# A change to a kernel

A Trainium2 kernel in Tile for eight cores. Each change is traced through the code before it is run; then its result is given, and at the end why.

## The inputs

From the reference program:

~~~python
kernel_name = 'mk_cond_seq_d2_seqx_r4_deab61'
~~~

The reference program's inputs, by name, type and shape, before any split over the cores:

~~~text
x: bfloat16 [128, 64, 288]
cond_1152: bfloat16 [128, 288]
L0_cond_w_mod: bfloat16 [288, 1728]
L0_cond_b_mod: bfloat16 [1728]
L0_cond_w_qkv: bfloat16 [288, 864]
L0_cond_b_qkv: bfloat16 [864]
L0_cond_g_q: bfloat16 [18]
L0_cond_g_k: bfloat16 [18]
L0_cond_w_proj: bfloat16 [288, 288]
L0_cond_b_proj: bfloat16 [288]
L0_cond_w1: bfloat16 [288, 1152]
L0_cond_b1: bfloat16 [1152]
L0_cond_w2: bfloat16 [1152, 288]
L0_cond_b2: bfloat16 [288]
L1_cond_W_qkv: bfloat16 [288, 864]
L1_cond_b_qkv: bfloat16 [864]
L1_cond_W_proj: bfloat16 [288, 288]
L1_cond_b_proj: bfloat16 [288]
L1_cond_W_fc1: bfloat16 [288, 1152]
L1_cond_b_fc1: bfloat16 [1152]
L1_cond_W_fc2: bfloat16 [1152, 288]
L1_cond_b_fc2: bfloat16 [288]
L1_cond_W_ada: bfloat16 [288, 1728]
L1_cond_b_ada: bfloat16 [1728]
~~~

## The kernel

This version passes the check below.

~~~python
import contextlib
import heapq
import numpy as np
import ml_dtypes
import concourse.bass as bass
import concourse.tile as tile
from concourse import mybir
BF = mybir.dt.bfloat16
F32 = mybir.dt.float32
ACT = mybir.ActivationFunctionType
ALU = mybir.AluOpType
AX = mybir.AxisListType
NT = 8
H = 288
EPS = 1e-6
EXPSET = "natural_log_exp_and_others"
GELUSET = "gelu_apprx_tanh_and_others"
HOP = 0.13
MLP_LAG = 3.0
def input_shard_spec():
    ax = ("core_a", "core_b", "hbm")
    return {"x": (ax, None, None), "cond_1152": (ax, None)}
class Tok:
    def __init__(self, pool):
        self.pool, self.idx, self.left = pool, None, 0
    def __call__(self):
        return self.pool.bufs[self.idx]
class Pool:
    def __init__(self, bufs):
        self.bufs, self.free = bufs, list(range(len(bufs)))
    def tok(self):
        return Tok(self)
class Op:
    __slots__ = ("eng", "dur", "lat", "fn", "deps", "toks", "alloc", "tab", "prio", "seq", "end", "ndep", "succ",
                 "rt", "nbytes", "grp")
class Sched:
    def __init__(self):
        self.ops, self.lastw, self.readers = [], {}, {}
    def add(self, eng, dur, fn, r=(), w=(), tab=None, prio=0.0, nbytes=0, grp=None):
        o = Op()
        o.eng, o.dur, o.fn, o.tab, o.prio, o.seq = eng, dur, fn, tab, prio, len(self.ops)
        o.nbytes, o.grp = nbytes, grp
        o.lat = HOP
        o.deps, o.toks, o.alloc, o.succ, o.end = set(), [], [], [], None
        for key in list(r) + list(w):
            if isinstance(key, Tok):
                if key not in o.toks:
                    o.toks.append(key)
                    if key.left == 0:
                        o.alloc.append(key)
                    key.left += 1
        for key in r:
            if key in self.lastw:
                o.deps.add(self.lastw[key])
            self.readers.setdefault(key, []).append(o)
        for key in w:
            if key in self.lastw:
                o.deps.add(self.lastw[key])
            for p in self.readers.get(key, ()):
                if p is not o:
                    o.deps.add(p)
            self.lastw[key], self.readers[key] = o, []
        self.ops.append(o)
        return o
    def run(self):
        for o in self.ops:
            o.ndep = len(o.deps)
            o.rt = 0.0
            for d in o.deps:
                d.succ.append(o)
        engs = sorted({o.eng for o in self.ops})
        ready = {e: [] for e in engs}
        free_at = {e: 0.0 for e in engs}
        pend = []
        events = [0.0]
        for o in self.ops:
            if o.ndep == 0:
                heapq.heappush(pend, (0.0, o.seq, o))
        table, dmafree, frees, left = "E", 0.0, [], len(self.ops)
        gelu_left = {}
        for o in self.ops:
            if o.grp is not None:
                gelu_left[o.grp] = gelu_left.get(o.grp, 0) + 1
        cur = None
        order, now = [], 0.0
        while left:
            while pend and pend[0][0] <= now + 1e-9:
                o = heapq.heappop(pend)[2]
                ready[o.eng].append(o)
            while frees and frees[0][0] <= now + 1e-9:
                k = heapq.heappop(frees)[2]
                k.pool.free.append(k.idx)
            prog = False
            for e in engs:
                if free_at[e] > now + 1e-9 or not ready[e]:
                    continue
                best = None
                for o in ready[e]:
                    need = {}
                    for k in o.alloc:
                        need[k.pool] = need.get(k.pool, 0) + 1
                    if any(len(p.free) < n for p, n in need.items()):
                        continue
                    key = o.prio
                    if o.tab and o.tab != table:
                        if o.tab == "E" and cur is not None and gelu_left.get(cur, 0) > 0:
                            key += 2.0
                            if now - o.rt < 4.0:
                                continue
                        elif now - o.rt < 0.8:
                            continue
                        else:
                            key += 0.5
                    if best is None or (key, o.seq) < best[0]:
                        best = ((key, o.seq), o)
                if best is None:
                    continue
                o = best[1]
                ready[e].remove(o)
                start = now
                if o.tab and o.tab != table:
                    table = o.tab
                    start += 1.3
                    order.append(table)
                if o.grp is not None:
                    cur = o.grp
                    gelu_left[cur] -= 1
                for k in o.alloc:
                    k.idx = k.pool.free.pop(0)
                order.append(o)
                fin = start + o.dur
                free_at[e] = fin
                if o.nbytes:
                    dmafree = max(dmafree, fin + 0.9) + o.nbytes / 330e3
                    fin = dmafree + 1.0
                o.end = fin
                heapq.heappush(events, free_at[e])
                for k in o.toks:
                    k.left -= 1
                    if k.left == 0:
                        heapq.heappush(frees, (fin + HOP, len(order) * 8 + o.toks.index(k), k))
                        heapq.heappush(events, fin + HOP)
                for s in o.succ:
                    s.ndep -= 1
                    s.rt = max(s.rt, fin + o.lat)
                    if s.ndep == 0:
                        heapq.heappush(pend, (s.rt, s.seq, s))
                        heapq.heappush(events, s.rt)
                        if s.tab:
                            for dt in (0.8, 4.0):
                                heapq.heappush(events, s.rt + dt)
                left -= 1
                prog = True
            if not prog:
                while events and events[0] <= now + 1e-9:
                    heapq.heappop(events)
                if not events:
                    raise RuntimeError("schedule deadlock: " + str([(o.eng, o.seq, o.prio) for e in engs for o in ready[e]]))
                now = heapq.heappop(events)
        self.total = max(o.end for o in self.ops)
        return order
def kernel(tc, ins, outs):
    nc = tc.nc
    PE, V, A, G, SP = nc.tensor, nc.vector, nc.scalar, nc.gpsimd, nc.sync
    ident_d = nc.inline_tensor(np.eye(128, dtype=ml_dtypes.bfloat16), name="ident_c")
    oh_d = nc.inline_tensor(np.repeat(np.eye(16, dtype=ml_dtypes.bfloat16), 64, axis=1), name="onehot_c")
    def lay(L, names):
        return {k: ins[f"L{L}_cond_{n}"] for k, n in zip(
            ("w_mod", "b_mod", "w_qkv", "b_qkv", "w_proj", "b_proj", "w1", "b1", "w2", "b2"), names)}
    D = [lay(0, ("w_mod", "b_mod", "w_qkv", "b_qkv", "w_proj", "b_proj", "w1", "b1", "w2", "b2")),
         lay(1, ("W_ada", "b_ada", "W_qkv", "b_qkv", "W_proj", "b_proj", "W_fc1", "b_fc1", "W_fc2", "b_fc2"))]
    NQ = [864, 1312]
    def tmm(n): return max(n * 0.000513, 0.03) + 0.002
    def tv(n): return (64 + n) / 960.0
    def ta(n): return (100 + n) / 1200.0
    def tg(n): return 0.1 + n * 0.0021
    sc = Sched()
    add = sc.add
    with contextlib.ExitStack() as es:
        cst = es.enter_context(tc.tile_pool(name="cst", bufs=1))
        dr = es.enter_context(tc.tile_pool(name="dr", bufs=1, space=bass.MemoryType.DRAM))
        ps = es.enter_context(tc.tile_pool(name="ps", bufs=1, space=bass.MemoryType.PSUM))
        es.enter_context(tc.manual_schedule())
        def mkpool(name, shape, dt, n):
            return Pool([cst.tile(shape, dt, name=f"{name}{i}") for i in range(n)])
        S = ps.tile([128, 4, 512], F32, name="S")
        pmm = Pool([ps.tile([128, 512], F32, name=f"mm{i}") for i in range(4)])
        pS1, pS2 = Pool([S]), Pool([S])
        ident = cst.tile([128, 128], BF, name="ident")
        x_sb = cst.tile([128, NT, H], BF, name="x_sb")
        xo = cst.tile([128, NT, H], BF, name="xo")
        cT = cst.tile([97, 3, 16], BF, name="cT")
        zT = [cst.tile([112, 3, NT, 128], BF, name=f"zT{i}") for i in range(2)]
        ones0 = cst.tile([128, 128], BF, name="ones0")
        gcol = cst.tile([128, 2], BF, name="gcol")
        gk = cst.tile([128, 1], F32, name="gk")
        mhalf = cst.tile([128, 1], F32, name="mhalf")
        sT = cst.tile([97, 3, 16], BF, name="sT")
        sil = cst.tile([96, 3, 16], F32, name="sil")
        wmod = cst.tile([97, 3, 1728], BF, name="wmod")
        stg = cst.tile([112, 3, 864], BF, name="stg")
        W = [dict(qkv=cst.tile([112, 3, NQ[L]], BF, name=f"wqkv{L}"),
                  proj=cst.tile([97, 3, H], BF, name=f"wproj{L}"),
                  w1=cst.tile([112, 3, 1152], BF, name=f"w1{L}"),
                  w2=cst.tile([128, 9, H], BF, name=f"w2{L}"),
                  b2=cst.tile([128, H], BF, name=f"b2{L}")) for L in range(2)]
        scX = [[cst.tile([96, 3, 16, 64], BF, name=f"scx{L}{i}") for i in range(2)] for L in range(2)]
        gt = [cst.tile([128, NT, 576], BF, name=f"gt{L}") for L in range(2)]
        gd = [dr.tile([16, 576], BF, name=f"gd{L}") for L in range(2)]
        p_s6 = mkpool("s6", [128, 6], F32, 4)
        p_mv = mkpool("mv", [128, 2], F32, 6)
        p_rs = mkpool("rs", [128, 1], F32, 6)
        p_z = mkpool("z", [128, H], BF, 4)
        p_qk = mkpool("qk", [128, 2, H], F32, 3)
        p_sq = mkpool("sq", [128, 2, H], BF, 2)
        p_ss = mkpool("ss", [128, 32], F32, 3)
        p_qn = mkpool("qn", [128, 2, 16, 32], BF, 3)
        p_vv = mkpool("vv", [128, 16, 19], BF, 5)
        p_oT = mkpool("oT", [97, 3, 128], BF, 3)
        p_q = mkpool("qT", [128, 4, 128], BF, 4)
        p_k = mkpool("kT", [128, 4, 128], BF, 4)
        p_m = mkpool("m", [128, 16], BF, 3)
        p_mT = mkpool("mT", [16, 128], BF, 3)
        p_at = mkpool("at", [128, 4, 4, 64], BF, 3)
        p_rc = mkpool("rc", [128, 16], F32, 3)
        p_on = mkpool("on", [128, H], BF, 3)
        p_rt = mkpool("rt", [128, H], BF, 3)
        p_hT = mkpool("hT", [128, 9, 256], BF, 3)
        p_gs = mkpool("gs", [16, 576], BF, 1)
        p_scs = mkpool("scs", [96, 3, 16], BF, 2)
        p_sh = mkpool("sh", [96, 3, 112], BF, 2)
        p_wsm = mkpool("wsm", [112, 32], F32, 2)
        p_ev = mkpool("every", [128, 8, 2 * H], BF, 2)
        A.preload_act_table_set(EXPSET)
        def dma(q, out, in_, w, nbytes, r=(), prio=-50.0):
            eng = {"SP": SP, "ACT": A}[q]
            add(q, 0.56 if q == "SP" else 0.1, lambda: eng.dma_start(out=out, in_=in_), r=r, w=w, nbytes=nbytes, prio=prio)
        def load_mod(L, q, prio):
            for k in range(3):
                dma(q, wmod[0:96, k, :], D[L]["w_mod"][96 * k:96 * k + 96, :], [("wmod", k)], 96 * 3456, prio=prio)
            dma(q, wmod[96:97, 2, :], D[L]["b_mod"][:].unsqueeze(0), [("wmod", 3)], 3456, prio=prio)
        def load_rest(L, q, prio):
            w, d = W[L], D[L]
            dma(q, w["proj"][0:96, :, :], d["w_proj"][:, :].rearrange("(k f) n -> f k n", k=3), [("proj", L)], 170000, prio=prio)
            dma(q, w["proj"][96:97, 2, :], d["b_proj"][:].unsqueeze(0), [("projb", L)], 600, prio=prio)
            dma(q, w["w1"][0:96, :, :], d["w1"][:, :].rearrange("(k f) n -> f k n", k=3), [("w1", L)], 663000, prio=prio)
            dma(q, w["w1"][96:112, 2, :], d["b1"][:].partition_broadcast(16), [("w1b", L)], 40000, prio=prio)
            dma(q, w["w2"][:, :, :], d["w2"][:, :].rearrange("(k f) n -> f k n", k=9), [("w2", L)], 663000, prio=prio)
            dma(q, w["b2"][0:1, :], d["b2"][:].unsqueeze(0), [("b2", L)], 600, prio=prio)
        for k in range(3):
            dma("ACT", cT[0:96, k, :], ins["cond_1152"][:, 96 * k:96 * k + 96].rearrange("b f -> f b"), [("cT", k)], 10000, prio=-60)
        load_mod(0, "SP", -59)
        xv = ins["x"][:].rearrange("(t b) n d -> (b n) t d", b=2)
        dma("ACT", x_sb[:, 0:2, :], xv[:, 0:2, :], [("x", 0), ("x", 1)], 147000, prio=-58)
        dma("ACT", ident[:], ident_d[:], ["ident"], 32768, prio=-57)
        dma("ACT", W[0]["qkv"][0:96, :, :], D[0]["w_qkv"][:, :].rearrange("(k f) n -> f k n", k=3), [("wq0", k) for k in range(3)], 498000, prio=-57)
        dma("ACT", W[0]["qkv"][96:112, 2, :], D[0]["b_qkv"][:].partition_broadcast(16), [("wq0", 3)], 28000, prio=-57)
        dma("SP", x_sb[:, 2:8, :], xv[:, 2:8, :], [("x", t) for t in range(2, 8)], 442000, prio=-55)
        for i in range(2):
            dma("ACT", zT[i][96:112, 2, :, :], oh_d[:].rearrange("b (t p) -> b t p", t=NT), [("oh", i)], 32768, prio=-56)
        add("DVE", 0.1, lambda: V.memset(gcol[:], 1.0), w=["gcol"], prio=-60)
        for j in range(4):
            for ci, nm in enumerate(("L0_cond_g_q", "L0_cond_g_k")):
                dma("SP", gcol[32 * j:32 * j + 18, ci:ci + 1], ins[nm][:].unsqueeze(1), [("gcol", j, ci)], 100, r=["gcol"], prio=-54)
        add("DVE", 0.1, lambda: V.tensor_tensor(gk[:], gcol[:, 0:1], gcol[:, 1:2], ALU.mult),
            r=[("gcol", j, ci) for j in range(4) for ci in range(2)], w=["gk"], prio=-20)
        for L in range(2):
            add("Pool", 0.3, lambda L=L: G.memset(W[L]["b2"][:], 0.0), w=[("b2", L)], prio=-60)
        load_rest(0, "SP", -50)
        add("Pool", 2.0, lambda: G.memset(W[1]["qkv"][:, 0:2, 0:1024], 0.0), w=[("wq1", 0), ("wq1", 1)], prio=-30)
        add("Pool", 1.0, lambda: G.memset(W[1]["qkv"][:, 2, 0:1024], 0.0), w=[("wq1", 2)], prio=-30)
        dma("SP", stg[0:96, :, :], D[1]["w_qkv"][:, :].rearrange("(k f) n -> f k n", k=3), ["stg"], 498000, prio=-45)
        dma("SP", stg[96:112, 2, :], D[1]["b_qkv"][:].partition_broadcast(16), ["stgb"], 28000, prio=-45)
        for k in range(3):
            rr = 112 if k == 2 else 96
            def f(k=k, rr=rr):
                G.tensor_copy(W[1]["qkv"][0:rr, k, 0:1024].rearrange("f (h e) -> f h e", e=32)[:, :, 0:18],
                              stg[0:rr, k, 0:576].rearrange("f (h e) -> f h e", e=18))
            add("Pool", 1.3, f, r=["stg", "stgb"], w=[("wq1", k)], prio=4.0)
            def f(k=k, rr=rr):
                G.tensor_copy(W[1]["qkv"][0:rr, k, 1024:1312], stg[0:rr, k, 576:864])
            add("Pool", 0.7, f, r=["stg", "stgb"], w=[("wq1v", k)], prio=4.0)
        add("DVE", 0.1, lambda: V.memset(W[1]["qkv"][96:112, 2, 512 + 18:1024:32], 1.0), w=[("wq1", 2)], prio=4.0)
        def zero_ones():
            V.memset(ones0[:], 0.0)
            V.memset(ones0[0:1, :], 1.0)
            V.memset(mhalf[:], -0.5)
            V.memset(sT[96:97, :, :], 1.0)
        add("DVE", 0.4, zero_ones, w=["ones0", "mhalf", "sT1"], prio=-60)
        for i in range(3):
            def f(i=i):
                G.memset(p_qn.bufs[i][:], 0.0)
                G.memset(p_qn.bufs[i][:, 1, :, 18:19], 1.0)
            add("Pool", 1.2, f, w=["init_qn"], prio=-59)
        for i in range(5):
            add("Pool", 0.2, lambda i=i: G.memset(p_vv.bufs[i][:, :, 18:19], 1.0), w=["init_vv"], prio=-58)
        for i in range(3):
            add("Pool", 0.2, lambda i=i: G.memset(p_oT.bufs[i][96:97, 2, :], 1.0), w=["init_oT"], prio=-58)
        for i in range(2):
            add("Pool", 0.4, lambda i=i: G.memset(p_sh.bufs[i][:], 0.0), w=["init_sh"], prio=-59)
        cks = [("cT", k) for k in range(3)]
        add("ACT", 0.15, lambda: A.activation(sil[:], cT[0:96], ACT.Exp, scale=-1.0), r=cks, w=["sil"], tab="E", prio=-40)
        add("DVE", 0.12, lambda: V.tensor_scalar(sil[:], sil[:], 1.0, None, ALU.add), w=["sil"], prio=-40)
        add("DVE", 0.12, lambda: V.reciprocal(sil[:], sil[:]), w=["sil"], prio=-40)
        add("DVE", 0.12, lambda: V.tensor_tensor(sT[0:96], cT[0:96], sil[:], ALU.mult), r=cks + ["sil", "sT1"], w=["sT"], prio=-40)
        w0 = W[0]["qkv"]
        for k in range(3):
            r = 112 if k == 2 else 96
            v4 = w0[0:r, k, 0:576].rearrange("f (h e) -> f h e", e=18)
            sm = p_wsm.tok()
            rk = [("wq0", k)] + ([("wq0", 3)] if k == 2 else [])
            add("DVE", tv(576), lambda r=r, v4=v4, sm=sm: V.tensor_reduce(sm()[0:r], v4, axis=AX.X, op=ALU.add), r=rk, w=[sm], prio=-35)
            add("DVE", 0.1, lambda r=r, sm=sm: V.tensor_scalar(sm()[0:r], sm()[0:r], 1.0 / 18.0, None, ALU.mult), w=[sm], prio=-35)
            add("DVE", tv(576), lambda r=r, v4=v4, sm=sm: V.tensor_tensor(
                v4, v4, sm()[0:r].unsqueeze(2).to_broadcast([r, 32, 18]), ALU.subtract), r=[sm], w=rk, prio=-35)
        def emit_mod(L, prio):
            w = W[L]
            wm = [("wmod", k) for k in range(4)]
            for i in range(2):
                pt = pmm.tok()
                def f(pt=pt, i=i):
                    p = pt()[0:96, 0:96].rearrange("p (v c b) -> p v c b", v=2, c=3)
                    for v in range(2):
                        vec = 3 * i + v
                        for c in range(3):
                            for k in range(3):
                                r = 97 if k == 2 else 96
                                PE.matmul(p[:, v, c, :], wmod[0:r, k, vec * H + 96 * c: vec * H + 96 * c + 96],
                                          sT[0:r, k, :], start=(k == 0), stop=(k == 2))
                add("PE", 18 * 0.05, f, r=wm + ["sT"], w=[pt], prio=prio + i)
                scs, sh = p_scs.tok(), p_sh.tok()
                add("DVE", 0.12, lambda pt=pt, scs=scs: V.tensor_scalar(
                    scs()[:], pt()[0:96, 48:96].rearrange("p (c b) -> p c b", c=3), 1.0, None, ALU.add), r=[pt], w=[scs], prio=prio + i)
                add("DVE", 0.12, lambda pt=pt, sh=sh: V.tensor_copy(
                    sh()[:, :, 96:112], pt()[0:96, 0:48].rearrange("p (c b) -> p c b", c=3)), r=[pt, "init_sh"], w=[sh], prio=prio + i)
                eng, ee = ("DVE", V) if L == 0 and i == 0 else ("Pool", G)
                for k in range(3):
                    add(eng, 1.1 if eng == "DVE" else 1.9, lambda scs=scs, i=i, k=k, ee=ee: ee.tensor_copy(
                        scX[L][i][:, k], scs()[:, k].unsqueeze(2).to_broadcast([96, 16, 64])), r=[scs], w=[("scx", L, i)], prio=prio + i)
                wt = w["qkv"] if i == 0 else w["w1"]
                if i == 0:
                    chunks = [(0, 432), (432, 432)] if L == 0 else [(0, 512), (512, 512), (1024, 288)]
                    rk = [(f"wq{L}", k) for k in range(4)] + [("wq1v", k) for k in range(3)]
                else:
                    chunks = [(0, 384), (384, 384), (768, 384)]
                    rk = [("w1", L), ("w1b", L)]
                for ci, (c0, n) in enumerate(chunks):
                    p2 = pmm.tok()
                    def f(p2=p2, sh=sh, c0=c0, n=n, wt=wt):
                        for k in range(3):
                            PE.matmul(p2()[0:112, 0:n], sh()[:, k, :], wt[0:96, k, c0:c0 + n], start=(k == 0), stop=(k == 2))
                    add("PE", 3 * tmm(n), f, r=[sh] + rk, w=[p2], prio=prio + i)
                    add("DVE", tv(n), lambda p2=p2, c0=c0, n=n, wt=wt: V.tensor_tensor(
                        wt[96:112, 2, c0:c0 + n], p2()[96:112, 0:n], wt[96:112, 2, c0:c0 + n], ALU.add),
                        r=[p2], w=[("wrow", L, i, ci)], prio=prio + i)
            gs = p_gs.tok()
            for i, vec in enumerate((2, 5)):
                pg = pmm.tok()
                def f(pg=pg, vec=vec):
                    for k in range(3):
                        r = 97 if k == 2 else 96
                        PE.matmul(pg()[0:16, 0:H], sT[0:r, k, :], wmod[0:r, k, vec * H:vec * H + H], start=(k == 0), stop=(k == 2))
                add("PE", 3 * tmm(H), f, r=wm + ["sT"], w=[pg], prio=prio)
                add("ACT", ta(H), lambda pg=pg, i=i, gs=gs: A.copy(gs()[:, i * H:(i + 1) * H], pg()[0:16, 0:H]), r=[pg], w=[gs], prio=prio)
            add("SP", 0.56, lambda gs=gs: SP.dma_start(out=gd[L][:], in_=gs()[:]), r=[gs], w=[("gd", L)], nbytes=20000, prio=prio)
            for b in range(2):
                src = gd[L][:].rearrange("(t b) n -> b t n", b=2)[b]
                dma("SP", gt[L][64 * b:64 * b + 64, :, :], src.partition_broadcast(64), [("gt", L, b)], 590000, r=[("gd", L)], prio=prio)
        def ln(L, i, t, prio):
            xs = x_sb[:, t, :]
            s6, mv, rs, z, tz = p_s6.tok(), p_mv.tok(), p_rs.tok(), p_z.tok(), pmm.tok()
            add("DVE", 0.37, lambda: V.bn_stats(s6()[:], xs), r=[("x", t)], w=[s6], prio=prio)
            add("DVE", 0.08, lambda: V.bn_aggr(mv()[:], s6()[:]), r=[s6], w=[mv], prio=prio)
            add("Pool", 0.18, lambda: G.tensor_scalar(rs()[:], mv()[:, 1:2], EPS, None, ALU.add), r=[mv], w=[rs], prio=prio)
            add("Pool", 0.5, lambda: G.tensor_tensor(rs()[:], rs()[:], mhalf[:], ALU.pow), r=["mhalf"], w=[rs], prio=prio)
            add("DVE", 0.27, lambda: V.tensor_scalar(z()[:], xs, mv()[:, 0:1], rs()[:], ALU.subtract, ALU.mult),
                r=[("x", t), mv, rs], w=[z], prio=prio)
            def f():
                o = tz()[:].bitcast(BF)
                for k in range(3):
                    PE.transpose(o[0:96, 128 * k:128 * k + 128], z()[:, 96 * k:96 * k + 96], ident[:])
            add("PE", 0.2, f, r=[z, "ident"], w=[tz], prio=prio)
            add("DVE", 0.27, lambda: V.tensor_tensor(
                zT[i][0:96, :, t, :], tz()[:].bitcast(BF)[0:96, 0:384].rearrange("p (k n) -> p k n", k=3),
                scX[L][i][:].rearrange("f k (t b) n -> f k t (b n)", b=2)[:, :, t, :], ALU.mult),
                r=[tz, ("scx", L, i), ("oh", i)], w=[("zT", i, t)], prio=prio)
        def attn(L, t):
            prio = 8.0 * L + t
            ln(L, 0, t, prio)
            z, w = zT[0], W[L]["qkv"]
            rr = lambda k: 112 if k == 2 else 96
            zk = [("zT", 0, t)] + [("wrow", L, 0, c) for c in range(2 + L)] + [(f"wq{L}", k) for k in range(3)]
            voff = 576 if L == 0 else 1024
            q, kk, vv = p_q.tok(), p_k.tok(), p_vv.tok()
            if L == 0:
                qk, sq, ss, qn, tq = p_qk.tok(), p_sq.tok(), p_ss.tok(), p_qn.tok(), pmm.tok()
                for g in range(2):
                    p = pmm.tok()
                    def f(p=p, g=g):
                        for k in range(3):
                            PE.matmul(p()[:, 0:H], z[0:rr(k), k, t, :], w[0:rr(k), k, g * H:(g + 1) * H], start=(k == 0), stop=(k == 2))
                    add("PE", 3 * tmm(H), f, r=zk, w=[p], prio=prio)
                    add("ACT", ta(H), lambda p=p, g=g: A.copy(qk()[:, g, :], p()[:, 0:H]), r=[p], w=[qk, (qk, g)], prio=prio)
                add("Pool", 1.35, lambda: G.tensor_tensor(sq()[:], qk()[:], qk()[:], ALU.mult), r=[qk], w=[sq], prio=prio)
                add("DVE", tv(576), lambda: V.tensor_reduce(
                    ss()[:], sq()[:].rearrange("p g (h e) -> p (g h) e", e=18), axis=AX.X, op=ALU.add), r=[sq], w=[ss], prio=prio)
                add("ACT", 0.12, lambda: A.activation(ss()[:], ss()[:], ACT.Ln, scale=1.0 / 18.0, bias=EPS), w=[ss], tab="E", prio=prio)
                add("ACT", 0.12, lambda: A.activation(ss()[:], ss()[:], ACT.Exp, scale=-0.5), w=[ss], tab="E", prio=prio)
                add("DVE", tv(576), lambda: V.tensor_tensor(
                    qn()[:].rearrange("p g h e -> p (g h) e")[:, :, 0:18], qk()[:].rearrange("p g (h e) -> p (g h) e", e=18),
                    ss()[:].unsqueeze(2).to_broadcast([128, 32, 18]), ALU.mult), r=[qk, ss, "init_qn"], w=[qn], prio=prio)
                def f():
                    o = tq()[:].bitcast(BF)
                    for c in range(8):
                        PE.transpose(o[:, c * 128:(c + 1) * 128], qn()[:].rearrange("p g h e -> p (g h e)")[:, c * 128:(c + 1) * 128], ident[:])
                add("PE", 0.53, f, r=[qn], w=[tq], prio=prio)
                add("ACT", ta(512), lambda: A.copy(q()[:].rearrange("p c n -> p (c n)"), tq()[:].bitcast(BF)[:, 0:512]), r=[tq], w=[q], prio=prio)
                add("DVE", 0.33, lambda: V.tensor_scalar(
                    kk()[:].rearrange("p c n -> p (c n)"), tq()[:].bitcast(BF)[:, 512:1024], gk[:], None, ALU.mult), r=[tq, "gk"], w=[kk], prio=prio)
            else:
                for g in range(2):
                    p, dst = pmm.tok(), (q, kk)[g]
                    def f(p=p, g=g):
                        for c in range(4):
                            for k in range(3):
                                c0 = g * 512 + c * 128
                                PE.matmul(p()[:, 128 * c:128 * c + 128], w[0:rr(k), k, c0:c0 + 128], z[0:rr(k), k, t, :], start=(k == 0), stop=(k == 2))
                    add("PE", 12 * tmm(128), f, r=zk, w=[p], prio=prio)
                    add("ACT", ta(512), lambda p=p, dst=dst: A.copy(dst()[:].rearrange("p c n -> p (c n)"), p()[:]), r=[p], w=[dst], prio=prio)
            pv = pmm.tok()
            def f():
                for k in range(3):
                    PE.matmul(pv()[:, 0:H], z[0:rr(k), k, t, :], w[0:rr(k), k, voff:voff + H], start=(k == 0), stop=(k == 2))
            add("PE", 3 * tmm(H), f, r=zk, w=[pv], prio=prio)
            add("ACT", ta(H), lambda: A.copy(vv()[:, :, 0:18], pv()[:, 0:H].rearrange("p (h e) -> p h e", e=18)), r=[pv, "init_vv"], w=[vv], prio=prio)
            S1, m, tm, mT = pS1.tok(), p_m.tok(), pmm.tok(), p_mT.tok()
            def f():
                for c in range(4):
                    for b in range(2):
                        for j in range(4):
                            PE.matmul(S[64 * b:64 * b + 64, j, 64 * c:64 * c + 64],
                                      q()[32 * j:32 * j + 18, c, 64 * b:64 * b + 64],
                                      kk()[32 * j:32 * j + 18, c, 64 * b:64 * b + 64], start=True, stop=True)
            add("PE", 0.5, f, r=[q, kk], w=[S1], prio=prio)
            add("DVE", 1.13, lambda: V.tensor_reduce(
                m()[:].rearrange("p (c j) -> p j c", j=4), S[:, :, 0:256].rearrange("p j (c k) -> p j c k", k=64),
                axis=AX.X, op=ALU.max, negate=True), r=[S1], w=[m], prio=prio)
            add("PE", 0.07, lambda: PE.transpose(tm()[:].bitcast(BF)[0:16, 0:128], m()[:], ident[:]), r=[m], w=[tm], prio=prio)
            add("DVE", 0.13, lambda: V.tensor_copy(mT()[:], tm()[:].bitcast(BF)[0:16, 0:128]), r=[tm], w=[mT], prio=prio)
            for c in range(4):
                add("SP", 0.56, lambda c=c: SP.dma_start(out=q()[18:128:32, c, :], in_=mT()[4 * c:4 * c + 4, :]),
                    r=[mT, q], w=[("qm", L, t, c)], nbytes=1024, prio=prio)
            S2, at, po = pS2.tok(), p_at.tok(), pmm.tok()
            def f():
                for c in range(4):
                    for b in range(2):
                        for j in range(4):
                            PE.matmul(S[64 * b:64 * b + 64, j, 256 + 64 * c:256 + 64 * c + 64],
                                      kk()[32 * j:32 * j + 19, c, 64 * b:64 * b + 64],
                                      q()[32 * j:32 * j + 19, c, 64 * b:64 * b + 64], start=True, stop=True)
            add("PE", 0.5, f, r=[q, kk] + [("qm", L, t, c) for c in range(4)], w=[S2], prio=prio)
            add("ACT", ta(1024), lambda: A.activation(at()[:].rearrange("p j c q -> p j (c q)"), S[:, :, 256:512], ACT.Exp,
                                                      scale=float(18 ** -0.5)), r=[S2], w=[at], tab="E", prio=prio)
            def f():
                o = po()[:, 0:304].rearrange("p (h e) -> p h e", e=19)
                for h in range(16):
                    for b in range(2):
                        PE.matmul(o[64 * b:64 * b + 64, h, :], at()[64 * b:64 * b + 64, h % 4, h // 4, :],
                                  vv()[64 * b:64 * b + 64, h, :], start=True, stop=True)
            add("PE", 0.65, f, r=[at, vv], w=[po], prio=prio)
            rc, on, tp, oT, pp = p_rc.tok(), p_on.tok(), pmm.tok(), p_oT.tok(), pmm.tok()
            add("DVE", 0.09, lambda: V.reciprocal(rc()[:], po()[:, 18:304:19]), r=[po], w=[rc], prio=prio)
            add("DVE", tv(H), lambda: V.tensor_tensor(
                on()[:].rearrange("p (h e) -> p h e", e=18), po()[:, 0:304].rearrange("p (h e) -> p h e", e=19)[:, :, 0:18],
                rc()[:].unsqueeze(2).to_broadcast([128, 16, 18]), ALU.mult), r=[po, rc], w=[on], prio=prio)
            def f():
                o = tp()[:].bitcast(BF)
                for k in range(3):
                    PE.transpose(o[0:96, 128 * k:128 * k + 128], on()[:, 96 * k:96 * k + 96], ident[:])
            add("PE", 0.2, f, r=[on], w=[tp], prio=prio)
            add("ACT", ta(384), lambda: A.copy(oT()[0:96].rearrange("p k n -> p (k n)"), tp()[:].bitcast(BF)[0:96, 0:384]),
                r=[tp, "init_oT"], w=[oT], prio=prio)
            def f():
                for k in range(3):
                    r = 97 if k == 2 else 96
                    PE.matmul(pp()[:, 0:H], oT()[0:r, k, :], W[L]["proj"][0:r, k, :], start=(k == 0), stop=(k == 2))
            add("PE", 3 * tmm(H), f, r=[oT, ("proj", L), ("projb", L)], w=[pp], prio=prio)
            resid(L, t, pp, 0, x_sb, prio)
            ln(L, 1, t, prio + 0.5)
        def resid(L, t, pp, i, dst, prio):
            rt = p_rt.tok()
            add("DVE", tv(H), lambda: V.tensor_tensor(rt()[:], pp()[:, 0:H], gt[L][:, t, i * H:(i + 1) * H], ALU.mult),
                r=[pp, ("gt", L, 0), ("gt", L, 1)], w=[rt], prio=prio)
            add("Pool", 0.7, lambda: G.tensor_tensor(dst[:, t, :], x_sb[:, t, :], rt()[:], ALU.add), r=[rt], w=[("x", t)], prio=prio)
        def mlp(L, pr):
            prio = 8.0 * L + 2 * pr + 1 + MLP_LAG
            hT = p_hT.tok()
            wk = [("zT", 1, 2 * pr), ("zT", 1, 2 * pr + 1)] + [("wrow", L, 1, c) for c in range(3)]
            for c0 in range(0, 9, 2):
                cs = list(range(c0, min(9, c0 + 2)))
                p = pmm.tok()
                def f(cs=cs, p=p):
                    for ci, c in enumerate(cs):
                        for k in range(3):
                            r = 112 if k == 2 else 96
                            PE.matmul(p()[:, 256 * ci:256 * ci + 256], W[L]["w1"][0:r, k, 128 * c:128 * c + 128],
                                      zT[1][0:r, k, 2 * pr:2 * pr + 2, :], start=(k == 0), stop=(k == 2))
                add("PE", 3 * len(cs) * tmm(256), f, r=wk, w=[p], prio=prio)
                add("ACT", ta(256 * len(cs)), lambda cs=cs, p=p: A.activation(
                    hT()[:, cs[0]:cs[-1] + 1, :].rearrange("p c n -> p (c n)"), p()[:, 0:256 * len(cs)], ACT.Gelu_apprx_tanh),
                    r=[p], w=[hT, (hT, c0)], tab="G", prio=prio, grp=(L, pr))
            for tl in range(2):
                t, p = 2 * pr + tl, pmm.tok()
                def f(tl=tl, p=p):
                    for c in range(9):
                        PE.matmul(p()[:, 0:H], hT()[:, c, 128 * tl:128 * tl + 128], W[L]["w2"][:, c, :], start=(c == 0), stop=False)
                    PE.matmul(p()[:, 0:H], ones0[:], W[L]["b2"][:], start=False, stop=True)
                add("PE", 10 * tmm(H), f, r=[hT, ("w2", L), ("b2", L), "ones0"], w=[p], prio=prio)
                resid(L, t, p, 1, x_sb if L == 0 else xo, prio)
        ov = outs[0][:].rearrange("(r t b) n d -> r (b n) t d", r=8, t=NT)
        def gather(pr):
            ev = p_ev.tok()
            prio = 30.0 + pr
            def f():
                e = ev()
                with tc.collective(replica_groups=[list(range(8))], shared_outs=[e[:]], sems=1) as cc:
                    (recv,) = cc.sems
                    cc.remote_dma_broadcast_einops(e[:], xo[:, 2 * pr:2 * pr + 2, :].rearrange("p t d -> p (t d)"),
                                                   remote_sem=recv, repeat="R p f -> S p R f")
                    cc.wait_inc(recv, 16, acquire=[e[:]])
            add("Pool", 5.0, f, r=[("x", 2 * pr), ("x", 2 * pr + 1)], w=[ev], prio=prio)
            for r in range(8):
                add("SP", 0.56, lambda r=r: SP.dma_start(
                    out=ov[r][:, 2 * pr:2 * pr + 2, :], in_=ev()[:, r, :].rearrange("p (t d) -> p t d", t=2)),
                    r=[ev], w=[("out", pr, r)], nbytes=147000, prio=prio)
        emit_mod(0, -30.0)
        for t in range(NT):
            attn(0, t)
        load_mod(1, "SP", -10.0)
        load_rest(1, "SP", -9.0)
        emit_mod(1, 3.0)
        for pr in range(4):
            mlp(0, pr)
        for t in range(NT):
            attn(1, t)
        for pr in range(4):
            mlp(1, pr)
        for pr in range(4):
            gather(pr)
        for o in sc.run():
            if isinstance(o, str):
                A.preload_act_table_set(EXPSET if o == "E" else GELUSET)
            else:
                o.fn()
        print("MODEL", sc.total)
~~~

## The check

Each version is built for the chip and then run in the instruction-level simulator with its race detector on. The run must end, and the outputs must be finite and agree with the reference within bounds. A version can fail by a data race, a semaphore race, a deadlock, NaN or inf, wrong values, a read of memory that it has not written, or a refusal by the build. The simulator fills memory that was never written with NaN and refuses most reads of bytes that still belong to an earlier tile. Tile gives a tile its slot at its first write; tiles of one tag take their slots in the order in which the code first writes them, while other ready work may be reordered; a deadlock over slots is found when the kernel is built.

## Change 1, to the kernel above

~~~diff
--- before.py
+++ after.py
@@ -189,14 +189,17 @@
         ident = cst.tile([128, 128], BF, name="ident")
         x_sb = cst.tile([128, NT, H], BF, name="x_sb")
         xo = cst.tile([128, NT, H], BF, name="xo")
-        cT = cst.tile([97, 3, 16], BF, name="cT")
+        c16 = cst.tile([16, H], BF, name="c16")
         zT = [cst.tile([112, 3, NT, 128], BF, name=f"zT{i}") for i in range(2)]
         ones0 = cst.tile([128, 128], BF, name="ones0")
-        gcol = cst.tile([128, 2], BF, name="gcol")
+        grow = cst.tile([1, 2, 4, 32], BF, name="grow")
+        one1 = cst.tile([1, 1], BF, name="one1")
+        gcol = cst.tile([128, 2], F32, name="gcol")
         gk = cst.tile([128, 1], F32, name="gk")
         mhalf = cst.tile([128, 1], F32, name="mhalf")
         sT = cst.tile([97, 3, 16], BF, name="sT")
-        sil = cst.tile([96, 3, 16], F32, name="sil")
+        sil = cst.tile([16, H], F32, name="sil")
+        sc16 = cst.tile([16, H], BF, name="sc16")
         wmod = cst.tile([97, 3, 1728], BF, name="wmod")
         stg = cst.tile([112, 3, 864], BF, name="stg")
         W = [dict(qkv=cst.tile([112, 3, NQ[L]], BF, name=f"wqkv{L}"),
@@ -235,10 +238,12 @@
         def dma(q, out, in_, w, nbytes, r=(), prio=-50.0):
             eng = {"SP": SP, "ACT": A}[q]
             add(q, 0.56 if q == "SP" else 0.1, lambda: eng.dma_start(out=out, in_=in_), r=r, w=w, nbytes=nbytes, prio=prio)
-        def load_mod(L, q, prio):
-            for k in range(3):
-                dma(q, wmod[0:96, k, :], D[L]["w_mod"][96 * k:96 * k + 96, :], [("wmod", k)], 96 * 3456, prio=prio)
-            dma(q, wmod[96:97, 2, :], D[L]["b_mod"][:].unsqueeze(0), [("wmod", 3)], 3456, prio=prio)
+        def load_mod(L, q, prio, halves):
+            for hf in halves:
+                c0, c1 = ((0, 576), (576, 1728))[hf]
+                dma(q, wmod[0:96, :, c0:c1], D[L]["w_mod"][:, c0:c1].rearrange("(k f) n -> f k n", k=3), [("wmod", hf)],
+                    288 * 2 * (c1 - c0), prio=prio)
+                dma(q, wmod[96:97, 2, c0:c1], D[L]["b_mod"][c0:c1].unsqueeze(0), [("wmodb", hf)], 3456, prio=prio)
         def load_rest(L, q, prio):
             w, d = W[L], D[L]
             dma(q, w["proj"][0:96, :, :], d["w_proj"][:, :].rearrange("(k f) n -> f k n", k=3), [("proj", L)], 170000, prio=prio)
@@ -247,23 +252,27 @@
             dma(q, w["w1"][96:112, 2, :], d["b1"][:].partition_broadcast(16), [("w1b", L)], 40000, prio=prio)
             dma(q, w["w2"][:, :, :], d["w2"][:, :].rearrange("(k f) n -> f k n", k=9), [("w2", L)], 663000, prio=prio)
             dma(q, w["b2"][0:1, :], d["b2"][:].unsqueeze(0), [("b2", L)], 600, prio=prio)
-        for k in range(3):
-            dma("ACT", cT[0:96, k, :], ins["cond_1152"][:, 96 * k:96 * k + 96].rearrange("b f -> f b"), [("cT", k)], 10000, prio=-60)
-        load_mod(0, "SP", -59)
         xv = ins["x"][:].rearrange("(t b) n d -> (b n) t d", b=2)
-        dma("ACT", x_sb[:, 0:2, :], xv[:, 0:2, :], [("x", 0), ("x", 1)], 147000, prio=-58)
-        dma("ACT", ident[:], ident_d[:], ["ident"], 32768, prio=-57)
-        dma("ACT", W[0]["qkv"][0:96, :, :], D[0]["w_qkv"][:, :].rearrange("(k f) n -> f k n", k=3), [("wq0", k) for k in range(3)], 498000, prio=-57)
-        dma("ACT", W[0]["qkv"][96:112, 2, :], D[0]["b_qkv"][:].partition_broadcast(16), [("wq0", 3)], 28000, prio=-57)
-        dma("SP", x_sb[:, 2:8, :], xv[:, 2:8, :], [("x", t) for t in range(2, 8)], 442000, prio=-55)
+        dma("ACT", c16[:], ins["cond_1152"][:, :], ["c16"], 10000, prio=-79)
+        dma("ACT", ident[:], ident_d[:], ["ident"], 60000, prio=-78)
+        dma("SP", x_sb[:, 0:2, :], xv[:, 0:2, :], [("x", 0), ("x", 1)], 147000, prio=-78)
+        load_mod(0, "SP", -77, (0,))
+        dma("ACT", W[0]["qkv"][0:96, :, :], D[0]["w_qkv"][:, :].rearrange("(k f) n -> f k n", k=3), [("wq0", k) for k in range(3)], 498000, prio=-77)
+        dma("ACT", W[0]["qkv"][96:112, 2, :], D[0]["b_qkv"][:].partition_broadcast(16), [("wq0", 3)], 28000, prio=-76)
         for i in range(2):
-            dma("ACT", zT[i][96:112, 2, :, :], oh_d[:].rearrange("b (t p) -> b t p", t=NT), [("oh", i)], 32768, prio=-56)
-        add("DVE", 0.1, lambda: V.memset(gcol[:], 1.0), w=["gcol"], prio=-60)
-        for j in range(4):
-            for ci, nm in enumerate(("L0_cond_g_q", "L0_cond_g_k")):
-                dma("SP", gcol[32 * j:32 * j + 18, ci:ci + 1], ins[nm][:].unsqueeze(1), [("gcol", j, ci)], 100, r=["gcol"], prio=-54)
-        add("DVE", 0.1, lambda: V.tensor_tensor(gk[:], gcol[:, 0:1], gcol[:, 1:2], ALU.mult),
-            r=[("gcol", j, ci) for j in range(4) for ci in range(2)], w=["gk"], prio=-20)
+            dma("SP", zT[i][96:112, 2, :, :], oh_d[:].rearrange("b (t p) -> b t p", t=NT), [("oh", i)], 32768, prio=-75)
+        dma("SP", x_sb[:, 2:8, :], xv[:, 2:8, :], [("x", t) for t in range(2, 8)], 442000, prio=-74)
+        load_mod(0, "SP", -73, (1,))
+        add("Pool", 0.1, lambda: G.memset(grow[:], 1.0), w=["grow"], prio=-90)
+        for ci, nm in enumerate(("L0_cond_g_q", "L0_cond_g_k")):
+            dma("SP", grow[:, ci, :, 0:18], ins[nm][:].partition_broadcast(4).unsqueeze(0), [("grow", ci)], 100, r=["grow"], prio=-72)
+        gp = pmm.tok()
+        def f():
+            for ci in range(2):
+                PE.matmul(gp()[:, ci:ci + 1], grow[:, ci, :, :].rearrange("o j e -> o (j e)"), one1[:], start=True, stop=True)
+        add("PE", 0.1, f, r=[("grow", 0), ("grow", 1), "ones0"], w=[gp], prio=-20)
+        add("DVE", 0.1, lambda: V.tensor_copy(gcol[:], gp()[:, 0:2]), r=[gp], w=["gcol"], prio=-20)
+        add("DVE", 0.1, lambda: V.tensor_tensor(gk[:], gcol[:, 0:1], gcol[:, 1:2], ALU.mult), r=["gcol"], w=["gk"], prio=-20)
         for L in range(2):
             add("Pool", 0.3, lambda L=L: G.memset(W[L]["b2"][:], 0.0), w=[("b2", L)], prio=-60)
         load_rest(0, "SP", -50)
@@ -285,6 +294,7 @@
             V.memset(ones0[:], 0.0)
             V.memset(ones0[0:1, :], 1.0)
             V.memset(mhalf[:], -0.5)
+            V.memset(one1[:], 1.0)
             V.memset(sT[96:97, :, :], 1.0)
         add("DVE", 0.4, zero_ones, w=["ones0", "mhalf", "sT1"], prio=-60)
         for i in range(3):
@@ -298,11 +308,18 @@
             add("Pool", 0.2, lambda i=i: G.memset(p_oT.bufs[i][96:97, 2, :], 1.0), w=["init_oT"], prio=-58)
         for i in range(2):
             add("Pool", 0.4, lambda i=i: G.memset(p_sh.bufs[i][:], 0.0), w=["init_sh"], prio=-59)
-        cks = [("cT", k) for k in range(3)]
-        add("ACT", 0.15, lambda: A.activation(sil[:], cT[0:96], ACT.Exp, scale=-1.0), r=cks, w=["sil"], tab="E", prio=-40)
-        add("DVE", 0.12, lambda: V.tensor_scalar(sil[:], sil[:], 1.0, None, ALU.add), w=["sil"], prio=-40)
-        add("DVE", 0.12, lambda: V.reciprocal(sil[:], sil[:]), w=["sil"], prio=-40)
-        add("DVE", 0.12, lambda: V.tensor_tensor(sT[0:96], cT[0:96], sil[:], ALU.mult), r=cks + ["sil", "sT1"], w=["sT"], prio=-40)
+        add("ACT", 0.3, lambda: A.activation(sil[:], c16[:], ACT.Exp, scale=-1.0), r=["c16"], w=["sil"], tab="E", prio=-70)
+        add("DVE", 0.36, lambda: V.tensor_scalar(sil[:], sil[:], 1.0, None, ALU.add), w=["sil"], prio=-70)
+        add("DVE", 0.36, lambda: V.reciprocal(sil[:], sil[:]), w=["sil"], prio=-70)
+        add("DVE", 0.36, lambda: V.tensor_tensor(sc16[:], c16[:], sil[:], ALU.mult), r=["c16", "sil"], w=["sc16"], prio=-70)
+        tc_ = pmm.tok()
+        def f():
+            o = tc_()[:].bitcast(BF)
+            for k in range(3):
+                PE.transpose(o[0:96, 16 * k:16 * k + 16], sc16[:, 96 * k:96 * k + 96], ident[0:16, 0:16])
+        add("PE", 0.2, f, r=["sc16", "ident"], w=[tc_], prio=-70)
+        add("DVE", 0.1, lambda: V.tensor_copy(sT[0:96], tc_()[:].bitcast(BF)[0:96, 0:48].rearrange("p (k b) -> p k b", k=3)),
+            r=[tc_, "sT1"], w=["sT"], prio=-70)
         w0 = W[0]["qkv"]
         for k in range(3):
             r = 112 if k == 2 else 96
@@ -310,12 +327,15 @@
             sm = p_wsm.tok()
             rk = [("wq0", k)] + ([("wq0", 3)] if k == 2 else [])
             add("DVE", tv(576), lambda r=r, v4=v4, sm=sm: V.tensor_reduce(sm()[0:r], v4, axis=AX.X, op=ALU.add), r=rk, w=[sm], prio=-35)
-            add("DVE", 0.1, lambda r=r, sm=sm: V.tensor_scalar(sm()[0:r], sm()[0:r], 1.0 / 18.0, None, ALU.mult), w=[sm], prio=-35)
-            add("DVE", tv(576), lambda r=r, v4=v4, sm=sm: V.tensor_tensor(
-                v4, v4, sm()[0:r].unsqueeze(2).to_broadcast([r, 32, 18]), ALU.subtract), r=[sm], w=rk, prio=-35)
+            if k == 1:
+                add("Pool", 0.18, lambda r=r, sm=sm: G.tensor_scalar(sm()[0:r], sm()[0:r], 1.0 / 18.0, None, ALU.mult), w=[sm], prio=-35)
+                add("Pool", 1.2, lambda r=r, v4=v4, sm=sm: G.tensor_tensor(
+                    v4, v4, sm()[0:r].unsqueeze(2).to_broadcast([r, 32, 18]), ALU.subtract), r=[sm], w=rk, prio=-35)
+            else:
+                add("DVE", tv(576), lambda r=r, v4=v4, sm=sm: V.scalar_tensor_tensor(
+                    v4, sm()[0:r].unsqueeze(2).to_broadcast([r, 32, 18]), -1.0 / 18.0, v4, ALU.mult, ALU.add), r=[sm], w=rk, prio=-35)
         def emit_mod(L, prio):
             w = W[L]
-            wm = [("wmod", k) for k in range(4)]
             for i in range(2):
                 pt = pmm.tok()
                 def f(pt=pt, i=i):
@@ -327,20 +347,25 @@
                                 r = 97 if k == 2 else 96
                                 PE.matmul(p[:, v, c, :], wmod[0:r, k, vec * H + 96 * c: vec * H + 96 * c + 96],
                                           sT[0:r, k, :], start=(k == 0), stop=(k == 2))
-                add("PE", 18 * 0.05, f, r=wm + ["sT"], w=[pt], prio=prio + i)
+                add("PE", 18 * 0.05, f, r=[("wmod", i), ("wmodb", i), "sT"], w=[pt], prio=prio + 20 * i if L == 0 else prio + i)
                 scs, sh = p_scs.tok(), p_sh.tok()
                 add("DVE", 0.12, lambda pt=pt, scs=scs: V.tensor_scalar(
-                    scs()[:], pt()[0:96, 48:96].rearrange("p (c b) -> p c b", c=3), 1.0, None, ALU.add), r=[pt], w=[scs], prio=prio + i)
+                    scs()[:], pt()[0:96, 48:96].rearrange("p (c b) -> p c b", c=3), 1.0, None, ALU.add), r=[pt], w=[scs], prio=prio + 20 * i if L == 0 else prio + i)
                 add("DVE", 0.12, lambda pt=pt, sh=sh: V.tensor_copy(
-                    sh()[:, :, 96:112], pt()[0:96, 0:48].rearrange("p (c b) -> p c b", c=3)), r=[pt, "init_sh"], w=[sh], prio=prio + i)
-                eng, ee = ("DVE", V) if L == 0 and i == 0 else ("Pool", G)
+                    sh()[:, :, 96:112], pt()[0:96, 0:48].rearrange("p (c b) -> p c b", c=3)), r=[pt, "init_sh"], w=[sh], prio=prio + 20 * i if L == 0 else prio + i)
                 for k in range(3):
-                    add(eng, 1.1 if eng == "DVE" else 1.9, lambda scs=scs, i=i, k=k, ee=ee: ee.tensor_copy(
-                        scX[L][i][:, k], scs()[:, k].unsqueeze(2).to_broadcast([96, 16, 64])), r=[scs], w=[("scx", L, i)], prio=prio + i)
+                    eng = ("DVE", "DVE", "ACT")[k] if L == 0 and i == 0 else "Pool"
+                    def f(scs=scs, i=i, k=k, eng=eng):
+                        src = scs()[:, k].unsqueeze(2).to_broadcast([96, 16, 64])
+                        if eng == "ACT":
+                            A.copy(scX[L][i][:, k], src)
+                        else:
+                            (V if eng == "DVE" else G).tensor_copy(scX[L][i][:, k], src)
+                    add(eng, {"DVE": 0.61, "ACT": 0.95, "Pool": 0.98}[eng], f, r=[scs], w=[("scx", L, i, k)], prio=prio + 20 * i if L == 0 else prio + i)
                 wt = w["qkv"] if i == 0 else w["w1"]
                 if i == 0:
                     chunks = [(0, 432), (432, 432)] if L == 0 else [(0, 512), (512, 512), (1024, 288)]
-                    rk = [(f"wq{L}", k) for k in range(4)] + [("wq1v", k) for k in range(3)]
+                    rk = [(f"wq{L}", k) for k in range(4)] + ([("wq1v", k) for k in range(3)] if L else [])
                 else:
                     chunks = [(0, 384), (384, 384), (768, 384)]
                     rk = [("w1", L), ("w1b", L)]
@@ -349,10 +374,10 @@
                     def f(p2=p2, sh=sh, c0=c0, n=n, wt=wt):
                         for k in range(3):
                             PE.matmul(p2()[0:112, 0:n], sh()[:, k, :], wt[0:96, k, c0:c0 + n], start=(k == 0), stop=(k == 2))
-                    add("PE", 3 * tmm(n), f, r=[sh] + rk, w=[p2], prio=prio + i)
+                    add("PE", 3 * tmm(n), f, r=[sh] + rk, w=[p2], prio=prio + 20 * i if L == 0 else prio + i)
                     add("DVE", tv(n), lambda p2=p2, c0=c0, n=n, wt=wt: V.tensor_tensor(
                         wt[96:112, 2, c0:c0 + n], p2()[96:112, 0:n], wt[96:112, 2, c0:c0 + n], ALU.add),
-                        r=[p2], w=[("wrow", L, i, ci)], prio=prio + i)
+                        r=[p2], w=[("wrow", L, i, ci)], prio=prio + 20 * i if L == 0 else prio + i)
             gs = p_gs.tok()
             for i, vec in enumerate((2, 5)):
                 pg = pmm.tok()
@@ -360,7 +385,7 @@
                     for k in range(3):
                         r = 97 if k == 2 else 96
                         PE.matmul(pg()[0:16, 0:H], sT[0:r, k, :], wmod[0:r, k, vec * H:vec * H + H], start=(k == 0), stop=(k == 2))
-                add("PE", 3 * tmm(H), f, r=wm + ["sT"], w=[pg], prio=prio)
+                add("PE", 3 * tmm(H), f, r=[("wmod", 0), ("wmodb", 0), ("wmod", 1), ("wmodb", 1), "sT"], w=[pg], prio=prio)
                 add("ACT", ta(H), lambda pg=pg, i=i, gs=gs: A.copy(gs()[:, i * H:(i + 1) * H], pg()[0:16, 0:H]), r=[pg], w=[gs], prio=prio)
             add("SP", 0.56, lambda gs=gs: SP.dma_start(out=gd[L][:], in_=gs()[:]), r=[gs], w=[("gd", L)], nbytes=20000, prio=prio)
             for b in range(2):
@@ -383,7 +408,7 @@
             add("DVE", 0.27, lambda: V.tensor_tensor(
                 zT[i][0:96, :, t, :], tz()[:].bitcast(BF)[0:96, 0:384].rearrange("p (k n) -> p k n", k=3),
                 scX[L][i][:].rearrange("f k (t b) n -> f k t (b n)", b=2)[:, :, t, :], ALU.mult),
-                r=[tz, ("scx", L, i), ("oh", i)], w=[("zT", i, t)], prio=prio)
+                r=[tz, ("oh", i)] + [("scx", L, i, k) for k in range(3)], w=[("zT", i, t)], prio=prio)
         def attn(L, t):
             prio = 8.0 * L + t
             ln(L, 0, t, prio)
@@ -536,7 +561,7 @@
         emit_mod(0, -30.0)
         for t in range(NT):
             attn(0, t)
-        load_mod(1, "SP", -10.0)
+        load_mod(1, "SP", -10.0, (0, 1))
         load_rest(1, "SP", -9.0)
         emit_mod(1, 3.0)
         for pr in range(4):
~~~

### Trace

1. Hunks in order.
 - Tiles: `cT` goes; `c16`, `grow`, `one1` and `sc16` come; `gcol` turns F32; `sil` becomes [16, 288].
 - `load_mod`: two column ranges, 0:576 and 576:1728, under the keys `("wmod", hf)` and `("wmodb", hf)`.
 - Startup DMAs: reordered; `oh` and `x` tiles 0 and 1 move to SP. `gcol` is now built by two K=1 matmuls into a `pmm` slot, from `grow` and `one1`.
 - `zero_ones`: a memset of `one1`.
 - SiLU: computed as [16, 288], then three PE transposes into a `pmm` slot and a copy to `sT`.
 - Weight centering: k=1 on Pool; k=0 and 2 by one `scalar_tensor_tensor`.
 - `emit_mod`: keys per half, new priorities, `scX` fills split over DVE, ACT and Pool with keys `("scx", L, i, k)`; `wq1v` leaves the L=0 reads.
 - `ln` reads the three `scx` keys; `load_mod(1)` loads both halves.

2. Space. Each partition gains c16 576, grow 512, one1 32, sc16 576 and 960 for sil, less 96 for cT: about 2.5 KiB. The large tiles sum to about 122,600 bytes and the pools to about 78,000, so near 203,100 after the change, against about 208 KiB. The sum stays about 9 KiB below the limit. PSUM is unchanged: S takes four banks and pmm four.

3. SiLU. `c16` is filled by DMA from `cond_1152`, shape [16, 288], which the old slices `[:, 96 * k:96 * k + 96]` confirm. Exp reads key `c16`; two in-place DVE steps chain on `sil`; the product lands in `sc16`. Transpose k=0 reads columns 0:96 and writes `o[0:96, 0:16]`; k=1 writes 16:32; k=2 reads 192:288 and writes 32:48. In and out are both bf16, and the identity slice is 16×16 for 16 input partitions. The Trainium skill's PSUM page says a 2-byte transpose writes slots in aligned pairs; every run here has 16 elements starting at a multiple of 32 bytes, so each lands in place. Does a later transpose erase an earlier one? Such a transpose clears bits, not data. The copy regroups 48 columns as [96, 3, 16], the layout `sT` had.

4. Row 96 of `sT`. `V.memset(sT[96:97, :, :], 1.0)` sits in `zero_ones`, which writes `sT1`; the copy into `sT` has `r=[tc_, "sT1"]`, and all `sT` users come after it.

5. `gcol`. The Pool memset fills all of `grow` with 1.0 under key `grow`; both DMAs have `r=["grow"]`. Destination `grow[:, ci, :, 0:18]` is [1, 4, 18]; the source is [18] broadcast to [4, 18], then [1, 4, 18]. The matmul has lhsT [1, 128], rhs [1, 1], output [128, 1]. Does anything write `one1` before it is read? `V.memset(one1[:], 1.0)` is inside `zero_ones`, whose key `ones0` is among the matmul's reads. The second matmul's `start=True` clears the bank's bits, but column 0 is already complete and its data stays. Partition 32j+e receives g[e] for e below 18 and 1.0 otherwise. Row 18 of each group keeps factor 1, which the ones row of `kk` needs. All 128 rows of `gp` columns 0:2 are written before the copy.

6. `gk` is F32 from two F32 columns and is used as the [128, 1] scalar. The products match the old ones up to rounding.

7. `wmod` halves. The first `emit_mod` trip, i=0, uses vec 0 and 1, columns 0:576, exactly half 0. Trip i=1 uses vec 3 and 4, columns 864:1440, inside half 1. The gates use vec 2 (576:864) and 5 (1440:1728) and list both halves. Bias row 96 is loaded per range. Could layer 1 overwrite `wmod` early? `load_mod(1, ...)` is added after the readers under the same keys, so `for p in self.readers.get(key, ())` makes each load depend on them.

8. Centering. For k=0 and 2 the new op is (sum · −1/18) + v4, the same value as v4 − mean. Its output coincides element for element with its second input. Both inputs begin at partition 0, so the Vector page's quadrant hang cannot apply. For k=1 Pool scales `sm`, then subtracts; all operands are in SBUF. The write key `("wq0", k)` puts each after its DMA and reduction. `p_wsm` has two slots for three tokens; the third is taken when one is freed, and no earlier consumer needs it.

9. Dropping `wq1v` for L=0: the shift-row matmuls read `W[0]["qkv"]` only, covered by `wq0` 0 to 3. Layer 1 keeps its three keys through `if L else []`.

10. `scX`. For L=0, i=0 the fills k=0 and 1 are on DVE and k=2 on ACT; the source is a [96, 16, 64] broadcast in SBUF, legal on each. `eng` is bound by default argument. `ln` waits on all three: `[("scx", L, i, k) for k in range(3)]`. No reader of the old key remains. `prio + 20 * i if L == 0 else prio + i` parses as intended: −30 and −10 for layer 0.

11. Could the four `pmm` slots deadlock? A `tz` holds its slot until `scx` is made, which itself needs a `pt` slot. Only x tiles 0 and 1 arrive early, so two `tz` slots are held; `tc_` and then `pt` fit in the others. Tiles 2 to 7 are issued on SP after half 0 of `wmod`, and about 1.6 MB of modelled traffic lands near 7 µs, while `pt` for i=0 is due near 6 µs. `tq` waits for `gk`, whose `gp` needs a slot: `grow` is modelled to arrive near 9 µs, and filling all slots with waiting `tq` would need several tiles past weights, shift rows and norms by then. The `pt` of i=1 is due near 10 µs, long before `ln(0, 1, t)`, which follows attention. No cycle shows in these estimates, though they are rough.

12. The real waits are Tile's, following the order in which the functions are called. Steps 3 to 10 find every producer called before its consumer, and `tok()` indices are fixed once `run()` returns.

13. No fault is found. The riskiest new access is the K=1 matmul pair reading `grow` and `one1`, closed by `r=[("grow", 0), ("grow", 1), "ones0"]`. The residual risk is slot order in the scheduler. The forecast is a pass.

Verdict before the run: it passes the check (chance of passing: 86 in 100).

### Result

The version read memory that it had not written, or went out of bounds.

~~~text
concourse.bass_interp.WorkerFailure: Worker process crashed during simulation: 1 (exit code 1), 2 (exit code 1), 3 (exit code 1), 4 (exit code 1), 5 (exit code 1), 6 (exit code 1), 7 (exit code 1), 8 (exit code 1)
Worker 1 raised RuntimeError: Attempt to read data for sbuf tensor one1_117 (id: 14) accessed memory that's uninitialized
(The other workers' errors are in this exception's `raised`, and on stderr.)
~~~

## Trying a fix

The message says that `one1` was read while uninitialized. Its only write, `V.memset(one1[:], 1.0)`, sits in `zero_ones`, and its only reader is the `gp` matmul pair. `Sched.add` looks up `self.lastw` when an op is added. The `gp` op is added before `zero_ones`, so its read of `"ones0"` finds no writer and gives no dependency. It is recorded in `self.readers`, and the later add of `zero_ones` takes a dependency on it. The functions are therefore called matmul first, memset second. Change 1's placement of that memset and the read `"ones0"` set this off. A repair can add the memset under its own key ahead of the matmul and drop the false read, which also holds `mhalf` and `sT1` back. Moving all of `zero_ones` would be a larger patch.

~~~diff
--- before.py
+++ after.py
@@ -265,4 +265,5 @@
         load_mod(0, "SP", -73, (1,))
         add("Pool", 0.1, lambda: G.memset(grow[:], 1.0), w=["grow"], prio=-90)
+        add("DVE", 0.1, lambda: V.memset(one1[:], 1.0), w=["one1"], prio=-90)
         for ci, nm in enumerate(("L0_cond_g_q", "L0_cond_g_k")):
             dma("SP", grow[:, ci, :, 0:18], ins[nm][:].partition_broadcast(4).unsqueeze(0), [("grow", ci)], 100, r=["grow"], prio=-72)
@@ -271,5 +272,5 @@
             for ci in range(2):
                 PE.matmul(gp()[:, ci:ci + 1], grow[:, ci, :, :].rearrange("o j e -> o (j e)"), one1[:], start=True, stop=True)
-        add("PE", 0.1, f, r=[("grow", 0), ("grow", 1), "ones0"], w=[gp], prio=-20)
+        add("PE", 0.1, f, r=[("grow", 0), ("grow", 1), "one1"], w=[gp], prio=-20)
         add("DVE", 0.1, lambda: V.tensor_copy(gcol[:], gp()[:, 0:2]), r=[gp], w=["gcol"], prio=-20)
         add("DVE", 0.1, lambda: V.tensor_tensor(gk[:], gcol[:, 0:1], gcol[:, 1:2], ALU.mult), r=["gcol"], w=["gk"], prio=-20)
@@ -295,5 +296,4 @@
             V.memset(ones0[0:1, :], 1.0)
             V.memset(mhalf[:], -0.5)
-            V.memset(one1[:], 1.0)
             V.memset(sT[96:97, :, :], 1.0)
         add("DVE", 0.4, zero_ones, w=["ones0", "mhalf", "sT1"], prio=-60)
~~~

The key `"one1"` now has a writer when the matmul is added, so `run()` must call the memset first. `zero_ones` no longer waits for `gp`, so `mhalf` and `sT1` are ready earlier in the model. Space is unchanged. The new risk is a different slot order: early `tz` tokens could crowd `pmm`, but only x tiles 0 and 1 arrive early and `pt` has a lower `prio` value. A second hidden fault weighs more, though none shows. A pass is likely. Chance of passing: 88 in 100.

The patched version passed the check.

The run confirms that `one1` is now written before the matmul pair and that the new order of ops builds and passes; the patched version was not run on a chip. The patch cures the fault and gives up no part of the change. It removes an edge, since `zero_ones` no longer waits for the `gp` op. Adding the whole of `zero_ones` above that op would serve too. The forecast's worry about slot order did not come true.

## Why change 1 failed

The rule comes from `Sched.add`: a key in `r=` becomes a dependency `if key in self.lastw`, so its writer must already have been added. Before the change `ones0` was read only in `mlp`, added long after `zero_ones`.

A chip would be harmed (not run): the code puts the read before the only write, so `gcol` and `gk`, which scales K in layer 0, take whatever the SBUF bytes held.

The trace in hindsight. Step 5 asked the right question and closed it wrongly: "`V.memset(one1[:], 1.0)` is inside `zero_ones`, whose key `ones0` is among the matmul's reads." It assumed that naming a key in `r=` orders the op after its writer wherever the writer is added. The diff shows the matmul's `add` well above the hunk that puts `one1` into `zero_ones`.

Step 12 repeats the error: "find every producer called before its consumer" is false for this pair. Step 13 then rests the pass on the very line that fails.

Step 11 misses the reversed edge as well. In the traced version the copy into `sT` waits for `sT1`, `zero_ones` waits for `gp`, and `gp` waits for `grow`. By the step's own estimate `grow` arrives near 9 µs, so `pt` for i=0 could not be due near 6 µs.

Step 7 had applied the rule correctly, noting that `load_mod(1, ...)` is "added after the readers" and so depends on them; the same test on `ones0` gives the fault. The byte count of step 2 holds on a recount, at 2,560 bytes of growth. The slot deadlock that step 11 considered did not occur in the patched version, which keeps that structure.

To carry over. Where a hand-written scheduler derives dependencies while ops are added, check for every new reader that the `add` writing its key stands earlier in the code; a key listed in `r=` before its writer gives no wait and makes the writer wait for the reader.
